# A change to a kernel

A Trainium2 kernel in Tile. Each change is traced through the code before it is run; then its result is given, and at the end why.

## The inputs

From the reference program:

~~~python
kernel_name = 'mk_sandwich_d2_jaxref_r8_c09c84'
~~~

The reference program's inputs, by name, type and shape:

~~~text
L0_attn_x: float32 [16, 512, 128]
L0_attn_w_qkv: float32 [3072, 128]
L0_attn_w_out: float32 [128, 1024]
L0_ffn_centroids: float32 [8, 128]
L0_ffn_ln_g: float32 [128]
L0_ffn_ln_b: float32 [128]
L0_ffn_w1: float32 [8, 128, 512]
L0_ffn_b1: float32 [8, 512]
L0_ffn_w2: float32 [8, 512, 128]
L0_ffn_b2: float32 [8, 128]
L1_attn_Wqkv: float32 [128, 384]
L1_attn_bqkv: float32 [384]
L1_attn_Wout: float32 [128, 128]
L1_attn_bout: float32 [128]
L1_ffn_W1: float32 [128, 512]
L1_ffn_b1: float32 [512]
L1_ffn_quantum_phases: float32 [512]
L1_ffn_quantum_weights_real: float32 [512]
L1_ffn_quantum_weights_imag: float32 [512]
L1_ffn_W2: float32 [512, 128]
L1_ffn_b2: float32 [128]
~~~

## The kernel

This version passes the check below. Parts that the changes do not touch are left out, as marked.

~~~python
import math
from contextlib import ExitStack
import numpy as np
import concourse.bass as bass
import concourse.tile as tile
from concourse import mybir
from concourse._compat import with_exitstack
from concourse.masks import make_identity
F32 = mybir.dt.float32
I32 = mybir.dt.int32
F32R = mybir.dt.float32r
BF16 = mybir.dt.bfloat16
AF = mybir.ActivationFunctionType
ALU = mybir.AluOpType
AX = mybir.AxisListType
PSUM = bass.MemoryType.PSUM
AFTER = mybir.DependencyInfo(mybir.DependencyClass.Sync, mybir.DependencyReason.DATA)
DRAM = bass.MemoryType.DRAM
P = 128
B, T, C = 16, 512, 128
NTB = T // P
NT = B * NTB
LN_EPS = 1e-5
RMS_EPS = 1e-6
H0, D0, WIN = 16, 64, 32
QT = 64
KW = QT + WIN
NEG = -1e30
# ... lines 29 to 37 stand in the diff
TWO_PI = 2.0 * math.pi
INV_2PI = 1.0 / TWO_PI
ROUND = 12582912.0
PI_A = 6.28125
PI_B = TWO_PI - PI_A
PI_IN = 3.1415925
TURN = 6.283185
def constants():
    t = np.arange(T, dtype=np.float32)
    def angles(d):
        inv = (1.0 / np.float32(10000.0) ** (np.arange(0, d, 2, dtype=np.float32) / np.float32(d))).astype(np.float32)
        return np.outer(t, inv).astype(np.float32).T
    a = angles(D0)
    rope0 = np.tile(np.stack([np.cos(a), np.sin(a)], 1), (4, 1, 1))
    a = angles(D1)
    rope1 = np.stack([np.cos(a), np.sin(a)], 1)
    rope1 = np.tile(np.repeat(rope1, H1 // 4, 0), (8, 1, 1))
    q, k = np.arange(QT)[:, None], np.arange(KW)[None, :]
    inside = (k >= q) & (k <= q + WIN)
    mask = np.stack([inside & (k + QT * i >= WIN) for i in range(T // QT)], 1)
    mask = np.where(mask, 0.0, NEG).reshape(QT, NTB, 2, KW).transpose(0, 2, 1, 3)
# ... lines 59 to 72 stand in the diff
        self.tc, self.nc, self.a = tc, tc.nc, a
        self.keep = ctx.enter_context(tc.tile_pool(name="keep", bufs=1))
        self.small = ctx.enter_context(tc.tile_pool(name="small", bufs=3))
    def const(self, shape, name, dtype=F32):
        return self.keep.tile(shape, dtype, name=name, tag=name)
def per_token(ap, n=P):
    return ap.unsqueeze(2).to_broadcast([ap.shape[0], ap.shape[1], n])
def stats(net, x4, name):
    nc, k = net.nc, x4.shape[1]
    st = net.small.tile([P, k, 6], F32, name=f"st_{name}", tag="st")
# ... lines 83 to 87 left out
def coeffs(net, mv, mul, add, name, r=None, nm=None):
    nc, k = net.nc, mv.shape[1]
    v = net.small.tile([P, k], F32, name=f"v_{name}", tag="cv")
    if r is None:
        r = net.small.tile([P, k], F32, name=f"r_{name}", tag="cr")
        nm = net.small.tile([P, k], F32, name=f"nm_{name}", tag="cnm")
    nc.vector.tensor_scalar(v, mv[:, :, 1], mul, add, op0=ALU.mult, op1=ALU.add)
    nc.gpsimd.tensor_tensor(r, v, net.mhalf[:, 0:1].to_broadcast([P, k]), ALU.pow)
    nc.vector.scalar_tensor_tensor(nm, mv[:, :, 0], -1.0, r, op0=ALU.mult, op1=ALU.mult)
    return r, nm
def scaled(net, out4, x4, r, nm):
    for j in range(x4.shape[1]):
        net.nc.vector.tensor_scalar(
            out4[:, j, :], x4[:, j, :], r[:, j : j + 1], nm[:, j : j + 1], op0=ALU.mult, op1=ALU.add
        )
def normed(net, pool, x4, name, mul=1.0, add=LN_EPS):
    r, nm = coeffs(net, stats(net, x4, name), mul, add, name)
    z = pool.tile([P, x4.shape[1], C], F32, name=f"z_{name}", tag="z")
# ... lines 106 to 110 left out
def normed_in(net, x4, name, out, scale=None, mul=1.0, add=LN_EPS):
# ... lines 112 to 120 left out
    nc.vector.tensor_scalar(v, mv[:, :, 1], mul, add, op0=ALU.mult, op1=ALU.add)
    r = net.small.tile([P, k], F32, name=f"r_{name}", tag="cr")
    nc.gpsimd.tensor_tensor(r, v, net.mhalf[:, 0:1].to_broadcast([P, k]), ALU.pow)
    yield 2
    nm = net.small.tile([P, k], F32, name=f"nm_{name}", tag="cnm")
    nc.vector.scalar_tensor_tensor(nm, mv[:, :, 0], -1.0, r, op0=ALU.mult, op1=ALU.mult)
    for j in range(k):
        if scale:
            scale(out[:, j, :], x4[:, j, :], r[:, j : j + 1], nm[:, j : j + 1])
        else:
            nc.gpsimd.tensor_scalar(
                out[:, j, :], x4[:, j, :], r[:, j : j + 1], nm[:, j : j + 1], op0=ALU.mult, op1=ALU.add
            )
def run_due(tasks, now):
    for task in list(tasks):
        if task[0] <= now:
            lag = next(task[1], None)
            if lag is None:
                tasks.remove(task)
            else:
                task[0] = now + lag
def transposed(net, psum, z4, name, tag):
    ps = psum.tile([P, T], F32, name=f"tp_{name}", tag=tag)
    for j in range(z4.shape[1]):
        net.nc.tensor.transpose(ps[:, j * P : (j + 1) * P], z4[:, j, :], net.ident)
    return ps
def setup(net):
    nc, a = net.nc, net.a
    net.x = []
    for b in range(B):
        xb = net.const([P, NTB, C], f"x{b}")
        net.x.append(xb)
    net.load_x = lambda b: nc.sync.dma_start(out=net.x[b], in_=a["L0_attn_x"][b].rearrange("(j p) d -> p j d", p=P))
    net.load_x(0)
    net.ident = net.const([P, P], "ident")
    make_identity(nc, net.ident)
    net.mhalf = net.const([P, 1], "mhalf")
    nc.gpsimd.memset(net.mhalf, -0.5)
    net.ones = net.const([P, P], "ones")
    nc.gpsimd.memset(net.ones, 1.0)
    net.zr = net.const([P, B, NTB], "zr")
# ... lines 162 to 168 stand in the diff
    at = 0
    net.col_at = {}
    for key, n in (
        ("L0_ffn_b1", E * FC), ("L1_ffn_b1", FC), ("L1_ffn_quantum_phases", FC),
        ("L1_ffn_quantum_weights_real", FC), ("L1_ffn_quantum_weights_imag", FC),
        ("L0_ffn_ln_g", 1), ("L0_ffn_ln_b", 1), ("L0_ffn_centroids", E),
    ):
        src = a[key]
        if key == "L0_ffn_b1":
# ... lines 178 to 180 left out
        nc.scalar.dma_start(out=rows[at : at + n, :], in_=src)
        net.col_at[key] = (at, n)
        at += n
    net.cols = net.const([P, P], "pcol")
    with net.tc.tile_pool(name="ps_setup", bufs=1, space=PSUM) as ps:
        pt = ps.tile([P, P], F32, name="pt_cols")
        nc.tensor.transpose(pt, rows, net.ident)
        nc.vector.tensor_copy(net.cols, pt)
    def col(key):
        i, n = net.col_at[key]
        return net.cols[:, i : i + n]
    net.col = col
def windowed_attention(net):
    nc, tc, a = net.nc, net.tc, net.a
    NU, NP, NC = 2 * B, H0 // 4, H0 * D0 // P
    HALF = D0 // 2
    with ExitStack() as ctx:
        wp = ctx.enter_context(tc.tile_pool(name="w0", bufs=1))
        rope = wp.tile([P, 2, T], F32, name="rope0")
        nc.scalar.dma_start(out=rope, in_=a["c_rope0"])
        mask = wp.tile([P, 2, NTB, KW], BF16, name="mask0")
        eye = wp.tile([P, P], BF16, name="eye0")
        nc.vector.tensor_copy(eye, net.ident)
        wqk = wp.tile([P, 2, NG, 2, P], F32, name="wqk")
        wv = wp.tile([P, H0 * D0], F32, name="wv")
        wo = wp.tile([P, NC, C], F32, name="wo0")
        with tc.tile_pool(name="wload", bufs=1) as lp, tc.tile_pool(name="ps_w", bufs=2, space=PSUM) as ps:
# ... lines 208 to 210 left out
            raw = lp.tile([P, 2 * NG, 2, C], F32, name="raw_qk")
# ... lines 212 to 220 left out
            for g in range(NG):
                pt = ps.tile([P, 2, 2, P], F32, name=f"pw_{g}", tag="pw")
# ... lines 223 to 226 left out
            for g in range(NC // 4):
                pt = ps.tile([P, 4, P], F32, name=f"pwv_{g}", tag="pw")
# ... lines 229 to 231 left out
            for g in range(NC // 4):
                pt = ps.tile([P, 4, P], F32, name=f"pwo_{g}", tag="pw")
# ... lines 234 to 245 left out
        tok = ctx.enter_context(tc.tile_pool(name="tok0", bufs=2))
        rp = ctx.enter_context(tc.tile_pool(name="turn0", bufs=2))
        up = ctx.enter_context(tc.tile_pool(name="unit0", bufs=2))
        sp = ctx.enter_context(tc.tile_pool(name="s0", bufs=3))
        dp = ctx.enter_context(tc.tile_pool(name="far0", bufs=3, space=DRAM))
        ps_s = ctx.enter_context(tc.tile_pool(name="ps0_s", bufs=1, space=PSUM))
        ps_q = ctx.enter_context(tc.tile_pool(name="ps0_q", bufs=1, space=PSUM))
        ps_x = ctx.enter_context(tc.tile_pool(name="ps0_x", bufs=3, space=PSUM))
        ps_o = ctx.enter_context(tc.tile_pool(name="ps0_o", bufs=1, space=PSUM))
        xnT, ao, oT, pairs, tasks = {}, {}, {}, {}, []
        def by_scalar(out, x, r, nm):
            nc.scalar.activation(out, x, AF.Identity, bias=nm, scale=r)
        def prepare(b):
# ... lines 259 to 261 left out
            pz = transposed(net, ps_x, z, f"a{b}", "x")
# ... lines 263 to 266 left out
        def project(u, kind, g):
            b, half = divmod(u, 2)
            n = f"{u}_{kind}_{g}"
            ps = ps_q.tile([P, 2, T], F32, name=f"pq_{n}", tag="q")
# ... lines 271 to 278 left out
            far = dp.tile([2, 2, 2, HALF, T], F32, name=f"far_{n}", tag="far")
# ... lines 280 to 283 left out
            at = kind * WIN
# ... lines 285 to 288 left out
        def values(u, j):
            b, half = divmod(u, 2)
            pv = ps_x.tile([P, T], F32, name=f"pv_{u}_{j}", tag="x")
            nc.tensor.matmul(
                pv, lhsT=xnT[b][:, WIN + j * P : WIN + (j + 1) * P], rhs=wv[:, half * T : (half + 1) * T],
                start=True, stop=True,
            )
            nc.scalar.copy(v_odd[u % 2][:, j, :], pv)
            if j == NTB - 1:
                odd, even = v_odd[u % 2], v_even[u % 2]
                nc.sync.dma_start(out=even[:64, 1:, :], in_=odd[64:, : NTB - 1, :])
                nc.sync.dma_start(out=even[64 : 64 + WIN, :, :], in_=odd[:WIN, :, :])
                nc.sync.dma_start(out=even[WIN:64, 0, :], in_=odd[P - WIN :, NTB - 1, :])
        def score(n):
# ... lines 303 to 305 left out
            for c in range(2):
                for r in range(2):
                    at = slice(64 * r, 64 * r + 64)
# ... lines 309 to 312 left out
            for j in range(NTB):
                for c in range(2):
                    t = j * P + c * 64
                    for r in range(2):
                        at = slice(64 * r, 64 * r + 64)
# ... lines 318 to 339 left out
        def turn(n):
            pr = pairs[n]
            prT = sp.tile([P, 2, 2, NTB, QT], F32, name=f"prT_{n}", tag="prT")
            pt = [ps_x.tile([P, 2, NTB, QT], F32, name=f"pt_{n}_{c}", tag="x") for c in range(2)]
            for r in range(2):
                for j in range(NTB):
                    for c in range(2):
                        at = slice(QT * c, QT * c + QT)
# ... lines 348 to 351 left out
        def products(n):
            u, p = divmod(n, NP)
            prT = pairs.pop(n)
            if p == 0:
                oT[u] = up.tile([P, NP, T], F32, name=f"oT_{u}", tag="oT")
            po = ps_o.tile([P, T], F32, name=f"po_{n}", tag="o")
            for j in range(NTB):
                for c in range(2):
                    v = (v_even, v_odd)[c][u % 2]
                    t = j * P + c * 64
                    for r in range(2):
                        at = (2 * p + r) * D0
                        nc.tensor.matmul(
                            po[D0 * r : D0 * r + D0, t : t + 64], lhsT=v[:KW, j, at : at + D0],
                            rhs=prT[:KW, c, r, j, :], start=True, stop=True,
                        )
            nc.vector.tensor_copy(oT[u][:, p, :], po)
        def project_out(u, part):
            b, half = divmod(u, 2)
            pf = ps_x.tile([P, 2, C], F32, name=f"pf_{u}_{part}", tag="x")
            o = oT[u]
            for i in range(2):
                j = 2 * part + i
# ... lines 375 to 379 left out
            if half == 0 and part == 0:
                ao[b] = tok.tile([P, NTB, C], F32, name=f"ao_{b}", tag="ao")
            to = ao[b][:, 2 * part : 2 * part + 2, :]
            if half == 0:
                nc.scalar.copy(to, pf)
            else:
                nc.vector.tensor_tensor(to, to, pf, ALU.add)
        def close(b):
            xb, o = net.x[b], ao.pop(b)
            yield 1
            yield from normed_in(net, o, f"ao{b}", o)
            nc.gpsimd.tensor_tensor(xb, xb, o, ALU.add)
            yield 1
            mv = stats(net, xb, f"e{b}")
            yield 1
            coeffs(net, mv, 1.0, LN_EPS, f"y{b}", net.yr[:, b, :], net.ynm[:, b, :])
            coeffs(net, mv, 1.0 + LN_EPS, LN_EPS * LN_EPS, f"ez{b}", net.zr[:, b, :], net.znm[:, b, :])
            yield 1
# ... lines 398 to 403 stand in the diff
            nc.scalar.activation(
# ... lines 405 to 418 stand in the diff
            for n in range(-NP - 2, NP * (NU + 2) + 16):
                u, p = divmod(n, NP)
                if 0 <= n - 1 < NP * NU:
                    weigh(n - 1)
                if 0 <= n < NP * NU:
                    score(n)
                ahead, k = divmod(n + NP + 2, NP)
                if ahead < NU:
                    kind, g = ((1, 0), (0, 0), (1, 1), (0, 1))[k]
                    task = project(ahead, kind, g)
                    tasks.append([n + next(task), task])
                if 0 <= u + 1 < NU and p >= 2:
                    values(u + 1, p - 1)
                if p == 0 and 0 <= u - 2 < NU:
                    project_out(u - 2, 1)
                    if u % 2:
                        tasks.append([n, close((u - 2) // 2)])
                if 0 <= n - 2 < NP * NU:
                    products(n - 2)
                if 0 <= n - 1 < NP * NU:
                    turn(n - 1)
                if 0 <= u + 1 < NU and p % 2:
                    values(u + 1, p // 2 * 3)
                if p == 2 and 0 <= u - 1 < NU:
                    project_out(u - 1, 0)
                if p == 0 and u % 2 and (u + 3) // 2 < B:
# ... lines 445 to 605 stand in the diff
    KR = 6 * D1
    with ExitStack() as ctx:
        wp = ctx.enter_context(tc.tile_pool(name="w1", bufs=1))
        raw = wp.tile([P, 3, H1, D1], F32, name="raw1")
        nc.sync.dma_start(out=raw, in_=a["L1_attn_Wqkv"].rearrange("c (s h d) -> c s h d", s=3, h=H1))
        rope = wp.tile([P, 2, T], F32, name="rope1")
        nc.scalar.dma_start(out=rope, in_=a["c_rope1"])
        w = wp.tile([P, 2, 2, 2, 2, HD, HQ], F32, name="wqk1")
        for half in range(2):
            for kind in range(2):
                of = raw[:, kind, :, half * HD : half * HD + HD].rearrange("c (z s r) d -> c r z d s", z=2, r=2)
                for r in range(2):
                    for z in range(2):
                        nc.vector.tensor_copy(w[:, half, kind, r, z], of[:, r, z])
        bias = wp.tile([P, 2], F32, name="bias1")
        bq = a["L1_attn_bqkv"].rearrange("(k z s r d o) -> k r z d s o", k=3, z=2, s=HQ, r=2, o=1)
        for half in range(2):
            for kind in range(2):
                for r in range(2):
                    for z in range(2):
                        at = ((kind * 2 + r) * 2 + z) * HD * HQ
                        nc.scalar.dma_start(
                            out=bias[at : at + HD * HQ, half : half + 1],
                            in_=bq[kind, r, z, half * HD : half * HD + HD],
                        )
        vbias = wp.tile([P, 1, H1 * D1], F32, name="vbias")
        nc.sync.dma_start(
            out=vbias[:, 0, :], in_=a["L1_attn_bqkv"].rearrange("(o n) -> o n", o=1)[:, 2 * C :].to_broadcast([P, C])
        )
        wo = wp.tile([P, C], F32, name="wo1")
        nc.sync.dma_start(out=wo, in_=a["L1_attn_Wout"])
        bout = wp.tile([P, 1, C], F32, name="bout")
        nc.sync.dma_start(
            out=bout[:, 0, :], in_=a["L1_attn_bout"].rearrange("(o c) -> o c", o=1).to_broadcast([P, C])
        )
        ones_row = net.ones[: H1, :]
        qs = [wp.tile([P, HQ, T], F32R, name=f"qs{i}") for i in range(5)]
        ks = [wp.tile([P, HQ, T], F32R, name=f"ks{i}") for i in range(5)]
# ... lines 644 to 656 left out
        dp = ctx.enter_context(tc.tile_pool(name="far1", bufs=2, space=DRAM))
        tok = ctx.enter_context(tc.tile_pool(name="tok1", bufs=2))
        rp = ctx.enter_context(tc.tile_pool(name="rope1p", bufs=1))
        op = ctx.enter_context(tc.tile_pool(name="out1", bufs=1))
        up = ctx.enter_context(tc.tile_pool(name="unit1", bufs=2))
        ep = ctx.enter_context(tc.tile_pool(name="e1", bufs=12))
        ps_s = ctx.enter_context(tc.tile_pool(name="ps1_s", bufs=2, space=PSUM))
        ps_e = ctx.enter_context(tc.tile_pool(name="ps1_e", bufs=3, space=PSUM))
        ps_o = ctx.enter_context(tc.tile_pool(name="ps1_o", bufs=1, space=PSUM))
# ... lines 666 to 669 left out
        def arrive(b):
            xb = net.x[b]
            hb = tok.tile([P, NTB, C], F32, name=f"hb_{b}", tag="fo")
            for j in range(NTB):
                n = b * NTB + j
                nc.gpsimd.indirect_dma_start(
                    out=hb[:, j, :], out_offset=None, in_=net.back,
                    in_offset=bass.IndirectOffsetOnAxis(ap=net.slots[:, n : n + 1], axis=0),
# ... lines 678 to 689 left out
        def project(b):
# ... lines 691 to 693 left out
            pz = two_banks(f"tp_f{b}")[:, 0, :]
# ... lines 695 to 700 left out
            ps = two_banks(f"pqk_{b}")
# ... lines 702 to 800 left out
                e = ep.tile([P, T], F32, name=f"ex_{b}_{k}_{r}", tag="ex")
# ... lines 802 to 821 left out
            sc = op.tile([P, T * H1 // P], F32, name=f"sc_{b}", tag="sc")
# ... lines 823 to 829 left out
            far = dp.tile([H1, 1, T], F32, name=f"far_{b}", tag="far")
# ... lines 831 to 844 left out
        heaps, nms, outs, weights, tasks = {}, {}, [], [], []
# ... lines 846 to 869 left out
def sine_ffn(net, out):
    nc, tc, a = net.nc, net.tc, net.a
    with ExitStack() as ctx:
        wp = ctx.enter_context(tc.tile_pool(name="w2", bufs=1))
        w1 = wp.tile([P, FF], F32, name="w1f")
        nc.sync.dma_start(out=w1, in_=a["L1_ffn_W1"])
        w2 = wp.tile([P, FC, C], F32, name="w2f")
        nc.sync.dma_start(out=w2, in_=a["L1_ffn_W2"].rearrange("(f p) d -> p f d", p=P))
        b2 = wp.tile([P, C], F32, name="b2f")
        nc.sync.dma_start(out=b2, in_=a["L1_ffn_b2"].rearrange("(o c) -> o c", o=1).to_broadcast([P, C]))
        b1, theta = net.col("L1_ffn_b1"), net.col("L1_ffn_quantum_phases")
        wr, wi = net.col("L1_ffn_quantum_weights_real"), net.col("L1_ffn_quantum_weights_imag")
        def column(name):
            return wp.tile([P, FC], F32, name=name)
# ... lines 884 to 905 left out
        nc.vector.scalar_tensor_tensor(base, b1, 0.1, r, op0=ALU.mult, op1=ALU.add)
        nc.vector.tensor_scalar(base, base, INV_2PI, None, op0=ALU.mult)
        tok = ctx.enter_context(tc.tile_pool(name="tok2", bufs=3))
        hp = ctx.enter_context(tc.tile_pool(name="hidden2", bufs=2))
        up = ctx.enter_context(tc.tile_pool(name="unit2", bufs=5))
        ps_t = ctx.enter_context(tc.tile_pool(name="ps2_t", bufs=1, space=PSUM))
        ps_h = ctx.enter_context(tc.tile_pool(name="ps2_h", bufs=5, space=PSUM))
        ps_o = ctx.enter_context(tc.tile_pool(name="ps2_o", bufs=2, space=PSUM))
# ... lines 914 to 916 left out
        def enter(b):
# ... lines 918 to 920 left out
            pz = transposed(net, ps_t, z, f"g{b}", "t")
            zTs[b] = tok.tile([P, T], F32, name=f"zT2_{b}", tag="zT")
            nc.scalar.copy(zTs[b], pz)
        def hidden(b, f):
            u = f"{b}_{f}"
            if f == 0:
                hTs[b] = hp.tile([P, FC, T], F32, name=f"hT2_{b}", tag="hT")
            ph = ps_h.tile([P, T], F32, name=f"ph2_{u}", tag="h")
            nc.tensor.matmul(ph, lhsT=w1[:, f * P : (f + 1) * P], rhs=zTs[b], start=True, stop=True)
            turns = up.tile([P, T], F32, name=f"turns_{u}", tag="turns")
            nc.scalar.activation(turns, ph, AF.Identity, bias=base[:, f : f + 1], scale=0.1 * INV_2PI)
            yield 1
            whole = up.tile([P, T], F32, name=f"whole_{u}", tag="whole")
            nc.vector.tensor_scalar(whole, turns, ROUND, -ROUND, op0=ALU.add, op1=ALU.add)
            nc.gpsimd.tensor_tensor(turns, turns, whole, ALU.subtract)
            yield 1
            nc.scalar.activation(turns, turns, AF.Sin, scale=TURN)
            yield 1
            nc.vector.scalar_tensor_tensor(whole, turns, amp[:, f : f + 1], ph, op0=ALU.mult, op1=ALU.add)
            yield 1
            nc.scalar.activation(hTs[b][:, f, :], whole, AF.Relu, bias=b1[:, f : f + 1])
        def leave(b):
            xb, hT = net.x[b], hTs[b]
            po = ps_o.tile([P, NTB, C], F32, name=f"po2_{b}", tag="o")
            for j in range(NTB):
                for f in range(FC):
                    nc.tensor.matmul(
                        po[:, j, :], lhsT=hT[:, f, j * P : (j + 1) * P], rhs=w2[:, f, :],
                        start=(f == 0), stop=(f == FC - 1),
                    )
                yield 1
            o = tok.tile([P, NTB, C], F32, name=f"go_{b}", tag="go")
            nc.vector.tensor_tensor(o, po, b2.unsqueeze(1).to_broadcast([P, NTB, C]), ALU.add)
# ... lines 954 to 957 left out
        tasks = []
        with tc.manual_schedule():
            for now in range(-6, FC * B + 20):
                b, f = divmod(now, FC)
                if 0 <= b < B:
                    tasks.append([now, hidden(b, f)])
                for at, what in ((6, enter), (-FC - 4, leave)):
                    b, f = divmod(now + at, FC)
                    if f == 0 and 0 <= b < B:
                        tasks.append([now, what(b)])
                run_due(tasks, now)
            assert not tasks
@with_exitstack
# ... lines 971 to 978 stand in the diff
    for _ in attention:
        pass
    sine_ffn(net, out)
def kernel(**inputs):
    import concourse.bacc as bacc
    from concourse.bass_utils import run_bass_kernel_spmd as run
    nc = bacc.Bacc("TRN2", target_bir_lowering=False, num_devices=1)
    arrays, a = {}, {}
    for name, x in {**inputs, **constants()}.items():
        x = np.ascontiguousarray(x)
        arrays[f"in_{name}_dram"] = x
        a[name] = nc.dram_tensor(f"in_{name}_dram", x.shape, mybir.dt.from_np(x.dtype), kind="ExternalInput").ap()
    out = nc.dram_tensor("out_dram", (B, T, C), F32, kind="ExternalOutput").ap()
# ... lines 992 to 995 left out
~~~

## The check

Each version is built for the chip and then run in the instruction-level simulator with its race detector on. The run must end, and the outputs must be finite and agree with the reference within bounds. A version can fail by a data race, a semaphore race, a deadlock, NaN or inf, wrong values, a read of memory that it has not written, or a refusal by the build. The simulator fills memory that was never written with NaN and refuses most reads of bytes that still belong to an earlier tile. Tile gives a tile its slot at its first write; tiles of one tag take their slots in the order in which the code first writes them, while other ready work may be reordered; a deadlock over slots is found when the kernel is built. The race detector takes semaphore waits and drains, with what follows from them, as order. Queue order serves between TensorE's matmuls and transposes, except in the row-tile case below; on another engine it does not order a compute instruction's write after an earlier compute instruction's read, whatever the distance. It also counts as data races, when nothing orders them, two engines on one PSUM bank and 32-partition quadrant, reads included; two matmuls from different row tiles of one tiling mode into one bank and quadrant; and two Pool instructions in which different Q7 cores both read or both write the same 16 partitions, the cores being counted from each operand's start partition. A wait on an engine's compute instruction covers its earlier compute instructions. Most reads of SBUF or PSUM bytes last written under another tensor's name are refused, padding included.

## Change 1, to the kernel above

~~~diff
--- before.py
+++ after.py
@@ -29,9 +29,11 @@
 E, FF = 8, 512
 CAP = B * T // E
 FC = FF // P
-SHIFTS = list(range(27, -1, -3))
-NC0 = 3
-NCR = 7
+SHIFTS = list(range(29, 1, -3)) + [0]
+NR = len(SHIFTS)
+NCAND = 8
+HR = 32
+FAR = 3.4028234663852886e38
 H1, D1 = 16, 8
 NG, NJ, PADH = 4, 4, 32
 SCALE1 = D1 ** -0.5
@@ -59,14 +61,24 @@
     mask = np.concatenate([mask, mask])
     i = np.arange(P)
     tri = i[:, None] < i[None, :]
-    cand = [0xBFFFFFFF, 0x00000000, 0x40000000]
-    for s in SHIFTS:
-        cand += [j << s for j in range(1, NCR + 1)]
-    cand = np.tile(np.array(cand, np.uint32).view(np.int32), (P, 1))
+    c, g = i // B, i % B
+    u = (c.astype(np.uint32) << SHIFTS[0]).astype(np.uint32)
+    first = np.where(c == 0, 0, np.where(u >> 31, u ^ np.uint32(1 << 31), ~u))
+    steps = [first] + [np.where(c < 4, c, 0) << x if x == 0 else c << x for x in SHIFTS[1:]]
+    steps = np.stack(steps, 1).astype(np.uint32).view(np.int32)
+    cc = np.arange(NCAND)
+    weight = np.stack([np.where((cc > 0) & ((cc < 4) | (x > 0)), 2.0 ** x, 0.0) for x in SHIFTS])
+    weight = np.tile(weight.reshape(1, -1), (P, 1))
+    pick = c[:, None] == cc[None, :]
+    same = c[:, None] == c[None, :]
+    lower = same & (g[:, None] < g[None, :])
+    hr = np.tile(np.arange(HR)[None, :], (P, 1))
+    slot = i[:, None] + P * cc[None, :]
+    route = np.concatenate([weight, pick, same, lower, tri, hr, hr + 1, slot, i[:, None]], 1)
     f = np.float32
     return {
         "c_rope0": rope0.astype(f), "c_rope1": rope1.astype(f), "c_mask": mask.astype(f),
-        "c_tri": tri.astype(f), "c_cand": cand,
+        "c_steps": steps, "c_route": route.astype(f),
     }
 class Net:
     def __init__(self, ctx, tc, a):
@@ -162,7 +174,6 @@
     net.znm = net.const([P, B, NTB], "znm")
     net.yr = net.const([P, B, NTB], "yr")
     net.ynm = net.const([P, B, NTB], "ynm")
-    net.scores = net.const([P, E, NT], "scores")
     net.slots = net.const([P, NT], "slots", I32)
     rows = net.const([P, P], "prow")
     nc.gpsimd.memset(rows, 0.0)
@@ -398,6 +409,7 @@
             z = tok.tile([P, NTB, C], F32, name=f"z_e{b}", tag="z")
             for j in range(NTB):
                 by_scalar(z[:, j, :], xb[:, j, :], net.zr[:, b, j : j + 1], net.znm[:, b, j : j + 1])
+            nc.sync.dma_start(out=net.seen[b * T : b * T + T, :].rearrange("(j p) d -> p j d", p=P), in_=z)
             yield 2
             pz = transposed(net, ps_x, z, f"e{b}", "x")
             nT = tok.tile([P, T], F32, name=f"nT_{b}", tag="nT")
@@ -405,14 +417,11 @@
                 nT, pz, AF.Identity, bias=net.col("L0_ffn_ln_b"), scale=net.col("L0_ffn_ln_g")
             )
             yield 1
-            pe = ps_x.tile([P, NTB, E], F32, name=f"pe_{b}", tag="x")
-            for j in range(NTB):
-                nc.tensor.matmul(
-                    pe[:, j, :], lhsT=nT[:, j * P : (j + 1) * P], rhs=net.col("L0_ffn_centroids"), start=True, stop=True
-                )
-            nc.vector.tensor_copy(
-                net.scores[:, :, b * NTB : (b + 1) * NTB].rearrange("p e j -> p j e"), pe
-            )
+            pe = ps_x.tile([E, T], F32, name=f"pe_{b}", tag="x")
+            nc.tensor.matmul(pe, lhsT=net.col("L0_ffn_centroids"), rhs=nT, start=True, stop=True)
+            sc = tok.tile([E, T], F32, name=f"sc_{b}", tag="sc")
+            nc.vector.tensor_copy(sc, pe)
+            nc.sync.dma_start(out=net.scores[:, b, :], in_=sc)
         with tc.manual_schedule():
             for _ in prepare(0):
                 pass
@@ -445,161 +454,276 @@
                     tasks.append([n, prepare((u + 3) // 2)])
                 run_due(tasks, n)
             assert not tasks
-def assignment(net):
-    nc, tc, a = net.nc, net.tc, net.a
-    with ExitStack() as ctx:
-        kp = ctx.enter_context(tc.tile_pool(name="route", bufs=1))
-        rp = ctx.enter_context(tc.tile_pool(name="round", bufs=2))
-        ps = ctx.enter_context(tc.tile_pool(name="ps_route", bufs=2, space=PSUM))
-        cand = kp.tile([P, NC0 + NCR * len(SHIFTS)], I32, name="cand")
-        nc.sync.dma_start(out=cand, in_=a["c_cand"])
-        tri = kp.tile([P, P], F32, name="tri")
-        nc.sync.dma_start(out=tri, in_=a["c_tri"])
-        ones = kp.tile([P, E * NT], F32, name="ones_row")
-        nc.gpsimd.memset(ones, 1.0)
-        free = kp.tile([P, NT], F32, name="free")
-        nc.gpsimd.memset(free, 1.0)
-        take = kp.tile([P, E, NT], F32, name="take")
-        def reached(score, f, n, name):
-            cmp = rp.tile([P, n, NT], F32, name=f"cmp_{name}", tag=f"cmp{n}")
-            nc.vector.tensor_tensor(
-                cmp, score.unsqueeze(1).to_broadcast([P, n, NT]), f.unsqueeze(2).to_broadcast([P, n, NT]), ALU.is_ge
-            )
-            cnt = rp.tile([P, n], F32, name=f"cnt_{name}", tag=f"cnt{n}")
-            nc.vector.tensor_reduce(cnt, cmp, AX.X, ALU.add)
-            tot = ps.tile([P, n], F32, name=f"tot_{name}", tag="tot")
-            nc.tensor.matmul(tot, lhsT=net.ones, rhs=cnt, start=True, stop=True)
-            ok = rp.tile([P, n], F32, name=f"ok_{name}", tag=f"ok{n}")
-            got = rp.tile([P, 1], F32, name=f"got_{name}", tag="got")
-            nc.vector.tensor_scalar(ok, tot, float(CAP), None, op0=ALU.is_ge, op1=ALU.add, accum_out=got)
-            return got
-        def before(x, n, name):
-            inside = ps.tile([P, n], F32, name=f"in_{name}", tag="inside")
-            nc.tensor.matmul(inside, lhsT=tri, rhs=x, start=True, stop=True)
-            whole = ps.tile([P, n], F32, name=f"wh_{name}", tag="whole")
-            nc.tensor.matmul(whole, lhsT=net.ones, rhs=x, start=True, stop=True)
-            upto = rp.tile([P, n], F32, name=f"up_{name}", tag=f"upto{n}")
-            nc.vector.tensor_tensor_scan(upto, ones[:, :n], whole, 0.0, op0=ALU.mult, op1=ALU.add)
-            nc.vector.tensor_tensor(upto, upto, whole, ALU.subtract)
-            nc.vector.tensor_tensor(upto, upto, inside, ALU.add)
-            return upto
-        for e in range(E - 1):
-            own = net.scores[:, e, :]
-            gone = rp.tile([P, NT], F32, name=f"gone_{e}", tag="gone")
-            nc.vector.tensor_scalar(gone, free, -1.0, 3.4028234663852886e38, op0=ALU.add, op1=ALU.mult)
-            score = rp.tile([P, NT], F32, name=f"score_{e}", tag="score")
-            nc.vector.tensor_tensor(score, own, gone, ALU.add)
-            got = reached(score, cand[:, :NC0].bitcast(F32), NC0, f"{e}")
-            flip = rp.tile([P, 1], I32, name=f"flip_{e}", tag="flip")
-            nc.vector.tensor_scalar(flip, got, 2.0, -1.0, op0=ALU.is_ge, op1=ALU.add)
-            odd = rp.tile([P, 1], F32, name=f"odd_{e}", tag="odd")
-            nc.vector.scalar_tensor_tensor(odd, flip, -2.0, got, op0=ALU.mult, op1=ALU.add)
-            cur = rp.tile([P, 1], I32, name=f"cur_{e}", tag="cur")
-            nc.vector.tensor_scalar(cur, odd, -2.0, float(2 ** 30), op0=ALU.add, op1=ALU.mult)
-            for n, shift in enumerate(SHIFTS):
-                c = cand[:, NC0 + NCR * n : NC0 + NCR * (n + 1)]
-                f = rp.tile([P, NCR], I32, name=f"f_{e}_{n}", tag="f")
-                nc.vector.tensor_scalar(f, c, cur, flip, op0=ALU.bitwise_or, op1=ALU.bitwise_xor)
-                got = reached(score, f.bitcast(F32), NCR, f"{e}_{n}")
-                bits = rp.tile([P, 1], I32, name=f"bits_{e}_{n}", tag="bits")
-                nc.vector.tensor_scalar(bits, got, float(2 ** shift), None, op0=ALU.mult)
-                new = rp.tile([P, 1], I32, name=f"cur_{e}_{n}", tag="cur")
-                nc.vector.tensor_tensor(new, cur, bits, ALU.bitwise_or)
-                cur = new
-            least = rp.tile([P, 1], I32, name=f"least_{e}", tag="least")
-            nc.vector.tensor_tensor(least, cur, flip, ALU.bitwise_xor)
-            th = least.bitcast(F32)
-            above = rp.tile([P, NT], F32, name=f"above_{e}", tag="above")
-            n_above = rp.tile([P, 1], F32, name=f"n_above_{e}", tag="n_above")
-            nc.vector.scalar_tensor_tensor(above, own, th, free, op0=ALU.is_gt, op1=ALU.mult, accum_out=n_above)
-            equal = rp.tile([P, NT], F32, name=f"equal_{e}", tag="equal")
-            nc.vector.scalar_tensor_tensor(equal, own, th, free, op0=ALU.is_equal, op1=ALU.mult)
-            tot = ps.tile([P, 1], F32, name=f"tot_above_{e}", tag="tot")
-            nc.tensor.matmul(tot, lhsT=net.ones, rhs=n_above, start=True, stop=True)
-            open_ = rp.tile([P, 1], F32, name=f"open_{e}", tag="open")
-            nc.vector.tensor_scalar(open_, tot, -1.0, float(CAP), op0=ALU.mult, op1=ALU.add)
-            rank = before(equal, NT, f"eq{e}")
-            nc.vector.scalar_tensor_tensor(equal, rank, open_, equal, op0=ALU.is_lt, op1=ALU.mult)
-            nc.vector.tensor_tensor(take[:, e, :], above, equal, ALU.add)
-            nc.vector.tensor_tensor(free, free, take[:, e, :], ALU.subtract)
-        nc.vector.tensor_copy(take[:, E - 1, :], free)
-        flat = take.rearrange("p e n -> p (e n)")
-        place = before(flat, E * NT, "slot")
-        nc.vector.tensor_tensor(place, place, flat, ALU.mult)
-        slot = rp.tile([P, NT], F32, name="slot_f", tag="slot_f")
-        nc.vector.tensor_reduce(slot, place.rearrange("p (e n) -> p n e", e=E), AX.X, ALU.add)
-        nc.vector.tensor_copy(net.slots, slot)
 def experts(net):
     nc, tc, a = net.nc, net.tc, net.a
     HT = CAP // 2
+    NS = CAP // P
     with ExitStack() as ctx:
-        dp = ctx.enter_context(tc.tile_pool(name="dram_e", bufs=1, space=DRAM))
-        sent = dp.tile([B * T, C], F32, name="sent")
-        back = net.back
-        zp = ctx.enter_context(tc.tile_pool(name="ez", bufs=4))
-        assignment(net)
-        kp = ctx.enter_context(tc.tile_pool(name="ek", bufs=1))
-        wp = ctx.enter_context(tc.tile_pool(name="ew", bufs=3))
-        ep = ctx.enter_context(tc.tile_pool(name="ee", bufs=2))
-        b2 = kp.tile([P, E, C], F32, name="b2_all")
-        nc.sync.dma_start(
-            out=b2, in_=a["L0_ffn_b2"].rearrange("(o e) d -> o e d", o=1).to_broadcast([P, E, C])
-        )
-        scattered = []
-        for b in range(B):
-            z = zp.tile([P, NTB, C], F32, name=f"z_s{b}", tag="z")
-            for j in range(NTB):
-                nc.scalar.activation(
-                    z[:, j, :], net.x[b][:, j, :], AF.Identity,
-                    bias=net.znm[:, b, j : j + 1], scale=net.zr[:, b, j : j + 1],
+        kp = ctx.enter_context(tc.tile_pool(name="route", bufs=1))
+        fp = ctx.enter_context(tc.tile_pool(name="field", bufs=1))
+        dp = ctx.enter_context(tc.tile_pool(name="field2", bufs=2))
+        op = ctx.enter_context(tc.tile_pool(name="own", bufs=2))
+        rp = ctx.enter_context(tc.tile_pool(name="round", bufs=2))
+        wp = ctx.enter_context(tc.tile_pool(name="ew", bufs=2))
+        xp = ctx.enter_context(tc.tile_pool(name="ex", bufs=2))
+        ep = ctx.enter_context(tc.tile_pool(name="ee", bufs=1))
+        ps_c = ctx.enter_context(tc.tile_pool(name="ps_c", bufs=2, space=PSUM))
+        ps_r = ctx.enter_context(tc.tile_pool(name="ps_r", bufs=1, space=PSUM))
+        ps_i = ctx.enter_context(tc.tile_pool(name="ps_i", bufs=1, space=PSUM))
+        ps_t = ctx.enter_context(tc.tile_pool(name="ps_et", bufs=1, space=PSUM))
+        ps_h = ctx.enter_context(tc.tile_pool(name="ps_eh", bufs=2, space=PSUM))
+        ps_o = ctx.enter_context(tc.tile_pool(name="ps_eo", bufs=1, space=PSUM))
+        with tc.manual_schedule():
+            steps = kp.tile([P, NR], I32, name="steps")
+            nc.scalar.dma_start(out=steps, in_=a["c_steps"])
+            widths = [NR * NCAND, NCAND, P, P, P, HR, HR, NS, 1]
+            route = kp.tile([P, sum(widths)], F32, name="route_c")
+            nc.scalar.dma_start(out=route, in_=a["c_route"])
+            at = np.cumsum([0] + widths)
+            weight, pick, same, lower, tri, hr0, hr1, slot_no, row_no = (
+                route[:, at[i] : at[i + 1]] for i in range(len(widths))
+            )
+            owns = {}
+            def load_own(e):
+                owns[e] = op.tile([P, T], F32, name=f"own_{e}", tag="own")
+                nc.scalar.dma_start(
+                    out=owns[e],
+                    in_=net.scores[e].rearrange("(o b) t -> o b t", o=1).to_broadcast([NCAND, B, T]),
                 )
-            for j in range(NTB):
-                n = b * NTB + j
-                one = nc.gpsimd.indirect_dma_start(
-                    out=sent, out_offset=bass.IndirectOffsetOnAxis(ap=net.slots[:, n : n + 1], axis=0),
-                    in_=z[:, j, :], in_offset=None,
-                )
-                tc.declare_no_dep(one.ins, group="scatter", reason="rows of different tokens")
-                tc.add_to_no_dep_group("scatter", one.ins)
-                scattered.append(one.ins.name)
-        with tc.tile_pool(name="ps_et", bufs=2, space=PSUM) as ps_t, tc.tile_pool(
-            name="ps_eh", bufs=3, space=PSUM
-        ) as ps_h, tc.tile_pool(name="ps_eo", bufs=3, space=PSUM) as ps_o:
+            load_own(0)
+            load_own(1)
+            ones = fp.tile([P, T], F32, name="ones_row")
+            nc.gpsimd.memset(ones, 1.0)
+            gone = fp.tile([P, T], F32, name="gone")
+            nc.gpsimd.memset(gone, 0.0)
+            slots = kp.tile([P, NT], F32, name="slots_f")
+            nc.gpsimd.memset(slots, 0.0)
             b1 = net.col("L0_ffn_b1")
-            for e in range(E):
+            weights = {}
+            def load_weights(e):
                 w1 = wp.tile([P, FF], F32, name=f"w1_{e}", tag="w1")
                 nc.sync.dma_start(out=w1, in_=a["L0_ffn_w1"][e])
                 w2 = wp.tile([P, FC, C], F32, name=f"w2_{e}", tag="w2")
                 nc.sync.dma_start(out=w2, in_=a["L0_ffn_w2"][e].rearrange("(f p) d -> p f d", p=P))
-                for h in range(2):
-                    u = f"{e}_{h}"
-                    at = e * CAP + h * HT
-                    xe = ep.tile([P, HT // P, C], F32, name=f"xe_{u}", tag="xe")
-                    read = nc.sync.dma_start(out=xe, in_=sent[at : at + HT, :].rearrange("(j p) d -> p j d", p=P))
-                    for name in scattered:
-                        tc.add_manual_dep(read.ins, name, AFTER)
-                    pz = transposed(net, ps_t, xe, f"x{u}", "t")
-                    xT = ep.tile([P, HT], F32, name=f"xT_{u}", tag="xT")
-                    nc.vector.tensor_scalar(
-                        xT, pz, net.col("L0_ffn_ln_g"), net.col("L0_ffn_ln_b"), op0=ALU.mult, op1=ALU.add
+                b2 = wp.tile([P, 1, C], F32, name=f"b2_{e}", tag="b2")
+                nc.sync.dma_start(out=b2[:, 0, :], in_=a["L0_ffn_b2"][e : e + 1, :].to_broadcast([P, C]))
+                weights[e] = w1, w2, b2
+            def serve(e, take):
+                yield 1
+                pt = ps_r.tile([P, NTB, B], F32, name=f"pt_{e}", tag="r")
+                for q in range(NTB):
+                    nc.tensor.transpose(pt[:, q, :], take[:B, q * P : (q + 1) * P], net.ident[:B, :B])
+                tk = rp.tile([P, NT], F32, name=f"tk_{e}", tag="tk")
+                nc.scalar.copy(tk.rearrange("p (g q) -> p q g", q=NTB), pt)
+                yield 1
+                pc = ps_r.tile([P, 2, NT], F32, name=f"pc_{e}", tag="r")
+                nc.tensor.matmul(pc[:, 0, :], lhsT=tri, rhs=tk, start=True, stop=True)
+                nc.tensor.matmul(pc[:, 1, :], lhsT=net.ones, rhs=tk, start=True, stop=True)
+                upto = rp.tile([P, NT], F32, name=f"upto_{e}", tag="upto")
+                yield 1
+                nc.vector.tensor_tensor_scan(upto, ones[:, :NT], pc[:, 1, :], 0.0, op0=ALU.mult, op1=ALU.add)
+                rank = rp.tile([P, NT], F32, name=f"rank_{e}", tag="rank")
+                nc.vector.tensor_tensor(rank, upto, pc[:, 1, :], ALU.subtract)
+                yield 1
+                nc.vector.tensor_tensor(rank, rank, pc[:, 0, :], ALU.add)
+                nc.vector.scalar_tensor_tensor(rank, rank, 1.0, tk, op0=ALU.add, op1=ALU.mult)
+                yield 1
+                hi = rp.tile([P, NT], F32, name=f"hi_{e}", tag="hi")
+                nc.vector.tensor_scalar(
+                    hi, rank, 1.0 / HR, -1.0 / HR - 0.5 * (HR - 1) / HR, op0=ALU.mult, op1=ALU.add
+                )
+                nc.vector.tensor_scalar(hi, hi, ROUND, -ROUND, op0=ALU.add, op1=ALU.add)
+                lo = rp.tile([P, NT], F32, name=f"lo_{e}", tag="lo")
+                nc.vector.scalar_tensor_tensor(lo, hi, -float(HR), rank, op0=ALU.mult, op1=ALU.add)
+                is_lo = dp.tile([P, NT, HR], BF16, name=f"is_lo_{e}", tag="is_lo")
+                nc.gpsimd.tensor_tensor(
+                    is_lo, per_token(lo, HR), hr1.unsqueeze(1).to_broadcast([P, NT, HR]), ALU.subtract
+                )
+                nc.scalar.activation(is_lo, is_lo, AF.Square)
+                nc.scalar.activation(is_lo, is_lo, AF.Relu, bias=1.0, scale=-1.0)
+                is_hi = dp.tile([P, NT, HR], BF16, name=f"is_hi_{e}", tag="is_hi")
+                part = NT // 4
+                for i in range(4):
+                    n = slice(part * i, part * (i + 1))
+                    yield 1
+                    nc.vector.tensor_tensor(
+                        is_hi[:, n, :], per_token(hi[:, n], HR),
+                        hr0.unsqueeze(1).to_broadcast([P, part, HR]), ALU.is_equal
                     )
-                    hT = ep.tile([P, FC, HT], F32, name=f"hT_{u}", tag="hT")
-                    for f in range(FC):
-                        ph = ps_h.tile([P, HT], F32, name=f"ph_{u}_{f}", tag="h")
-                        nc.tensor.matmul(ph, lhsT=w1[:, f * P : (f + 1) * P], rhs=xT, start=True, stop=True)
+                    nc.scalar.activation(is_hi[:, n, :], is_hi[:, n, :], AF.Copy, scale=row_no)
+                yield 1
+                before = fp.tile([P, NS, NT], BF16, name=f"before_{e}", tag="before")
+                nc.vector.tensor_tensor(
+                    before, upto.unsqueeze(1).to_broadcast([P, NS, NT]), per_token(slot_no, NT), ALU.is_le
+                )
+                yield 1
+                nn = rp.tile([P, NS], F32, name=f"nn_{e}", tag="nn")
+                nc.vector.tensor_reduce(nn, before, AX.X, ALU.add)
+                nc.vector.scalar_tensor_tensor(tk, tk, float(e * CAP - 1), rank, op0=ALU.mult, op1=ALU.add)
+                pi = ps_i.tile([P, NS], F32, name=f"pi_{e}", tag="i")
+                for i in range(NT // 8):
+                    for n in range(8 * i, 8 * i + 8):
+                        for k in range(NTB):
+                            nc.tensor.matmul(
+                                pi[HR * k : HR * (k + 1), :], lhsT=is_lo[:, n, :], rhs=is_hi[:, n, k::NTB],
+                                start=(n == 0), stop=(n == NT - 1),
+                            )
+                    if i == 0:
+                        nc.gpsimd.tensor_tensor(slots, slots, tk, ALU.add)
+                    yield 1
+                idx = kp.tile([P, NS], I32, name=f"idx_{e}", tag=f"idx_{e}")
+                nc.vector.scalar_tensor_tensor(idx, nn, float(P), pi, op0=ALU.mult, op1=ALU.add)
+                while done[0] < e - 1:
+                    yield 1
+                xe = xp.tile([P, NS, C], F32, name=f"xe_{e}", tag="xe")
+                for i in range(NS):
+                    nc.gpsimd.indirect_dma_start(
+                        out=xe[:, i, :], out_offset=None, in_=net.seen,
+                        in_offset=bass.IndirectOffsetOnAxis(ap=idx[:, i : i + 1], axis=0),
+                    )
+                    if i % 2:
+                        yield 1
+                yield 3
+                fetched.append((e, xe))
+            fetched, done = [], [0]
+            def values():
+                pieces = 0
+                def piece(*args, **kw):
+                    nonlocal pieces
+                    nc.tensor.matmul(*args, **kw)
+                    pieces += 1
+                    return pieces % 3 == 0
+                for e in range(E):
+                    while not fetched:
+                        yield
+                    which, xe = fetched.pop(0)
+                    assert which == e
+                    w1, w2, b2 = weights[e]
+                    for h in range(2):
+                        u = f"{e}_{h}"
+                        pz = transposed(net, ps_t, xe[:, 4 * h : 4 * h + 4, :], f"x{u}", "t")
+                        xT = ep.tile([P, HT], F32, name=f"xT_{u}", tag="xT")
                         nc.scalar.activation(
-                            hT[:, f, :], ph, AF.Gelu_apprx_tanh, bias=b1[:, e * FC + f : e * FC + f + 1]
+                            xT, pz, AF.Identity, bias=net.col("L0_ffn_ln_b"), scale=net.col("L0_ffn_ln_g")
                         )
-                    ho = ep.tile([P, HT // P, C], F32, name=f"ho_{u}", tag="ho")
-                    for j in range(HT // P):
-                        po = ps_o.tile([P, C], F32, name=f"po_{u}_{j}", tag="o")
+                        yield
+                        hT = ep.tile([P, FC, HT], F32, name=f"hT_{u}", tag="hT")
                         for f in range(FC):
-                            nc.tensor.matmul(
-                                po, lhsT=hT[:, f, j * P : (j + 1) * P], rhs=w2[:, f, :],
-                                start=(f == 0), stop=(f == FC - 1),
+                            ph = ps_h.tile([P, HT], F32, name=f"ph_{u}_{f}", tag="h")
+                            for j in range(HT // P):
+                                if piece(
+                                    ph[:, j * P : (j + 1) * P], lhsT=w1[:, f * P : (f + 1) * P],
+                                    rhs=xT[:, j * P : (j + 1) * P], start=True, stop=True,
+                                ) and j < HT // P - 1:
+                                    yield
+                            nc.scalar.activation(
+                                hT[:, f, :], ph, AF.Gelu_apprx_tanh, bias=b1[:, e * FC + f : e * FC + f + 1]
                             )
-                        nc.vector.tensor_tensor(ho[:, j, :], po, b2[:, e, :], ALU.add)
-                    nc.scalar.dma_start(out=back[at : at + HT, :].rearrange("(j p) d -> p j d", p=P), in_=ho)
+                        po = ps_o.tile([P, HT // P, C], F32, name=f"po_{u}", tag="o")
+                        for j in range(HT // P):
+                            for f in range(FC):
+                                if piece(
+                                    po[:, j, :], lhsT=hT[:, f, j * P : (j + 1) * P], rhs=w2[:, f, :],
+                                    start=(f == 0), stop=(f == FC - 1),
+                                ):
+                                    yield
+                        ho = ep.tile([P, HT // P, C], F32, name=f"ho_{u}", tag="ho")
+                        nc.vector.tensor_tensor(ho, po, b2.to_broadcast([P, HT // P, C]), ALU.add)
+                        at = e * CAP + h * HT
+                        nc.sync.dma_start(
+                            out=net.back[at : at + HT, :].rearrange("(j p) d -> p j d", p=P), in_=ho
+                        )
+                    done[0] += 1
+                    if e + 2 < E:
+                        load_weights(e + 2)
+            load_weights(0)
+            load_weights(1)
+            tasks, now = [], 0
+            worker = values()
+            def count(score, f, name):
+                hit = dp.tile([P, T], BF16, name=f"hit_{name}", tag="hit")
+                cnt = rp.tile([P, 1], F32, name=f"cnt_{name}", tag="cnt")
+                nc.vector.tensor_scalar(hit, score, f.bitcast(F32), None, op0=ALU.is_ge, op1=ALU.add, accum_out=cnt)
+                tot = ps_c.tile([P, NCAND], F32, name=f"tot_{name}", tag="tot")
+                nc.tensor.matmul(tot, lhsT=cnt.to_broadcast([P, P]), rhs=pick, start=True, stop=True)
+                return tot
+            score = owns[0]
+            for e in range(E - 1):
+                f, cur = steps[:, 0:1], None
+                pre = None
+                for r in range(NR):
+                    name = f"{e}_{r}"
+                    tot = count(score, f, name)
+                    if r:
+                        new = rp.tile([P, 1], I32, name=f"cur_{name}", tag="cur")
+                        nc.vector.tensor_tensor(new, cur, bits, ALU.bitwise_xor)
+                        cur = new
+                    if r == 0:
+                        if e + 1 < E - 1:
+                            pre = dp.tile([P, T], F32, name=f"pre_{e}", tag="pre")
+                            nc.gpsimd.tensor_tensor(pre, owns.pop(e + 1), gone, ALU.add)
+                    run_due(tasks, now)
+                    next(worker)
+                    now += 1
+                    enough = rp.tile([P, NCAND], F32, name=f"enough_{name}", tag="enough")
+                    got = rp.tile([P, 1], F32, name=f"got_{name}", tag="got")
+                    nc.vector.scalar_tensor_tensor(
+                        enough, tot, float(CAP), weight[:, NCAND * r : NCAND * (r + 1)], op0=ALU.is_ge, op1=ALU.mult,
+                        accum_out=got,
+                    )
+                    bits = rp.tile([P, 1], I32, name=f"bits_{name}", tag="bits")
+                    if r == 0:
+                        nc.vector.tensor_scalar(bits, got, -2.0 ** 31, None, op0=ALU.add)
+                        flip = rp.tile([P, 1], I32, name=f"flip_{name}", tag="flip")
+                        nc.vector.tensor_scalar(
+                            flip, bits, 31, 1, op0=ALU.arith_shift_right, op1=ALU.logical_shift_right
+                        )
+                        cur = flip
+                    else:
+                        nc.vector.tensor_scalar(bits, got, 1.0, None, op0=ALU.mult)
+                    f = rp.tile([P, 1], I32, name=f"f_{name}", tag="f")
+                    if r + 1 < NR:
+                        nc.vector.tensor_scalar(
+                            f, steps[:, r + 1 : r + 2], bits, cur, op0=ALU.bitwise_xor, op1=ALU.bitwise_xor
+                        )
+                    else:
+                        nc.vector.tensor_tensor(f, cur, bits, ALU.bitwise_xor)
+                th = f.bitcast(F32)
+                n2 = rp.tile([P, 2], F32, name=f"n2_{e}", tag="n2")
+                above = fp.tile([P, T], F32, name=f"above_{e}", tag="above")
+                nc.vector.tensor_scalar(above, score, th, None, op0=ALU.is_gt, op1=ALU.add, accum_out=n2[:, 0:1])
+                equal = fp.tile([P, T], F32, name=f"equal_{e}", tag="equal")
+                nc.vector.tensor_scalar(equal, score, th, None, op0=ALU.is_equal, op1=ALU.add, accum_out=n2[:, 1:2])
+                pn = ps_c.tile([P, 1], F32, name=f"pn_{e}", tag="tot")
+                nc.tensor.matmul(pn, lhsT=same, rhs=n2[:, 0:1], start=True, stop=False)
+                nc.tensor.matmul(pn, lhsT=lower, rhs=n2[:, 1:2], start=False, stop=True)
+                upto = fp.tile([P, T], F32, name=f"upto_eq{e}", tag="upto_eq")
+                nc.vector.tensor_tensor_scan(upto, ones, equal, 0.0, op0=ALU.mult, op1=ALU.add)
+                if pre is not None:
+                    nc.vector.scalar_tensor_tensor(pre, above, -FAR, pre, op0=ALU.mult, op1=ALU.add)
+                open_ = rp.tile([P, 1], F32, name=f"open_{e}", tag="open")
+                nc.vector.tensor_scalar(open_, pn, -1.0, float(CAP), op0=ALU.mult, op1=ALU.add)
+                nc.vector.scalar_tensor_tensor(equal, upto, open_, equal, op0=ALU.is_le, op1=ALU.mult)
+                if pre is not None:
+                    nc.vector.scalar_tensor_tensor(pre, equal, -FAR, pre, op0=ALU.mult, op1=ALU.add)
+                    score = pre
+                nc.gpsimd.tensor_tensor(above, above, equal, ALU.add)
+                take = fp.tile([P, T], F32, name=f"take_{e}", tag="take")
+                nc.scalar.activation(take, above, AF.Copy, scale=-FAR)
+                nc.gpsimd.tensor_tensor(gone, gone, take, ALU.add)
+                tasks.append([now, serve(e, above)])
+                if e + 2 < E - 1:
+                    load_own(e + 2)
+            rest = fp.tile([P, T], F32, name="rest", tag="equal")
+            nc.vector.tensor_scalar(rest, gone, 0.0, None, op0=ALU.is_equal)
+            tasks.append([now + NR, serve(E - 1, rest)])
+            going = True
+            while tasks or going:
+                run_due(tasks, now)
+                for _ in range(2):
+                    going = next(worker, "done") is None
+                now += 1
+            nc.vector.tensor_copy(net.slots, slots)
 def full_attention(net):
     nc, tc, a = net.nc, net.tc, net.a
     HS, HQ, HD = H1 // 2, H1 // 4, D1 // 2
@@ -971,8 +1095,11 @@
 def sandwich(ctx: ExitStack, tc: tile.TileContext, a: dict, out: bass.AP):
     net = Net(ctx, tc, a)
     setup(net)
+    far = ctx.enter_context(tc.tile_pool(name="dram", bufs=1, space=DRAM))
+    net.seen = far.tile([B * T, C], F32, name="seen")
+    net.scores = far.tile([E, B, T], F32, name="scores")
+    net.back = far.tile([B * T, C], F32, name="back")
     windowed_attention(net)
-    net.back = ctx.enter_context(tc.tile_pool(name="dram", bufs=1, space=DRAM)).tile([B * T, C], F32, name="back")
     attention = full_attention(net)
     next(attention)
     experts(net)
~~~

### Trace

1. Hunks in order.
- Constants: `SHIFTS`, `NR`, `NCAND`, `HR`, `FAR` replace the candidate counts.
- `constants()`: `c_steps` [128, NR] and `c_route` replace `c_cand` and `c_tri`.
- `setup`: SBUF `net.scores` goes.
- `close`: z is also sent to DRAM `net.seen`; `pe` becomes [E, T], goes through `sc` (pool `tok`) to DRAM `net.scores`.
- `assignment` goes; `experts` is rewritten with new pools, generators `serve` and `values`, and gathers instead of scatters.
- `sandwich`: `seen`, `scores` and `back` are made before `windowed_attention`.

2. Constants. `range(29, 1, -3)` gives 29, 26, …, 2, ten values; with 0 appended NR = 11. The digits cover bits 31–29 down to 4–2, then 1–0, and the last round zeroes candidates c ≥ 4 in both steps and weight. Route widths 88+8+128·3+32+32+8+1 = 545 match the nine concatenated blocks in order.

3. Do the search bits give the right float? In round 0, c = 4 gives key 0x80000000, float +0; c = 1 gives ~0x20000000 = 0xDFFFFFFF, about -3.7e19; c = 7 gives 0x60000000. `got` is the digit times 2^29, and `bits` = got - 2^31 fits int32 exactly. `flip` is (bits >> 31) >> 1, 0x7FFFFFFF for negatives and 0 otherwise. Then f = step ^ bits ^ flip is ~key or key ^ 2^31. In round 1 `new` = flip ^ bits is the prefix, and later rounds xor in the next digit. NaN candidates would need top digit 0, but all free scores exceed -3.7e19, so the digit is at least 1. Both pointer scalars are I32, as the Trainium skill asks of two [P, 1] scalars (VectorE scalar operands).

4. Count layout. `own` has partition c·16+b through a broadcast [8, 16, T] source into a [128, 512] tile; the bias load of the kernel, [4, 4, 1] into [16, 1], uses the same kind of shape split. The matmul with `cnt` broadcast and `pick` gives each partition the eight totals. A candidate is at least CAP exactly for a prefix of digits, so the sum of equal weights is the digit. `accum_out` is F32 although `hit` is BF16.

5. Ties. `same` sums the above-counts, `lower` the equal-counts of earlier batches; `upto` is inclusive and `is_le` against `open_` admits the first open tokens in token order. Both matmuls form one start/stop group in one bank. `pre` for e+1 is own + gone (takes through e-1) minus FAR times above and equal. A taken token sits near -FAR, never twice, so no infinity. At e = 6 `pre` is None; `score` is not needed again. `rest` is gone == 0, and -0 additions leave 0.

6. Slots of `own`, bufs 2: own_0 and own_1 loaded first; own_{e+2} is loaded at the end of e, when own_e was last read as score (e = 0) or by `pre_{e-1}`. Loads stop at own_6. `above` has one slot; `serve(e, above)` transposes it one tick after start, eleven ticks before the next write in code. `equal` is reused by `rest` after its last reader. No cycle.

7. `serve`, numeric. `tk[p, g·4+q]` is token n·128+p. `rank` is one-based or 0. `hi`: rank 1 gives -0.484, rounded to 0; rank 32 gives 0.484, 0; rank 33 gives 0.516, 1; rank 0 gives -0.516, -1, matching no hr0. `lo` is 1..32, matched against hr1; squares in BF16 stay 0 or at least 1, so Relu(1-x) is one-hot. Row numbers to 127 are exact in BF16. `pi[32k + lo, i]` takes hi = 4i+k, so slot = 128i + partition, the same as `slot_no`. `nn` counts the columns with cumulative count ≤ slot, which is the column. idx = 128·nn + p, and `seen` rows are b·512+j·128+p. `slots` gets e·1024-1+rank once per token.

8. PSUM groups of `pi`. Four quadrants open groups at once in one bank, each with its own start at n = 0. The Trainium skill's PSUM page makes zero regions bank × written quadrants, so groups in different quadrants are independent. K is 128 rows each, so these are column tiles, not row tiles. `pc`, `ph` and `po` finish each group before the next starts in that bank.

9. Banks: ps_c 2, ps_r 1, ps_i 1, ps_t 1, ps_h 2, ps_o 1, eight in all. The removed expert pools also held 2+3+3 = 8 after `next(attention)`, so the open attention generator holds none there.

10. Overlap of serves. One serve runs about 20 ticks to idx, the next starts 11 later. `pi_e` lives ticks 12–20, `pi_{e+1}` starts near 23. `before` is read by tick 12, rewritten near 22. `is_lo`, `is_hi`, `tk`, `nn` have two slots and at most two live. `r` is written pt, then pc a tick later after `tk` reads it; pc is last read by tick 4. No interleaved holding.

11. Can the generators hang? `xe` has two slots; `while done[0] < e - 1` holds the gather until expert e-2 is finished in code. e = 7 waits for done ≥ 6, and `values` advances through fetched experts 0..5 in the main loop and the tail. `load_weights(e + 2)` follows the last use of weights e. `next(worker)` without a default cannot end early, as expert 7 is fetched only in the tail. After it ends, "done" makes `going` false. The loop closes.

12. DRAM order. `seen` and `scores` are Tile tiles, written by DMA in `close` for all b, then read whole or by e; no dependency is waived now, so Tile tracks them and waits on completion. All 8192 rows and all [8, 16, 512] scores are written before the reads. `back` keeps its name for `arrive`.

13. Operand legality. GpSimd operands (`slots`, `is_lo`, `gone`, `pre`, `above`) are all SBUF and start at partition 0. Vector instructions take one PSUM tensor at most: `tot`+`weight`, `ones`+`pc`, `nn`+`pi`. Scalar `Copy` with a [128,1] scale and Relu with immediate bias 1.0 are forms that the ScalarE page admits; how the builder takes a float bias is not printed.

14. Space. New expert pools in KiB: about 3 in route, 13 in field, 22 in field2, 4 own, 4 round, 9 ew, 8 ex, 14 ee, near 77, against about 60 before. With keep (~36) and the printed attention tiles (~88, ten of them 8 KiB qs and ks) this comes near 201 of about 208. Lines 644 to 656 are left out, and where the first yield falls is not shown, so the total cannot be formed. `ee` at one buffer suggests a budget, but proves nothing.

15. Weighing. No printed line gives a fault. The riskiest new access is the gather from `net.seen` through `idx`, closed by `nn` and `pi` rebuilding exactly the row that the z DMA wrote. What stays open is SBUF space and builder details of operand forms. The forecast is a pass, with a build refusal as the main alternative.

Verdict before the run: it passes the check (chance of passing: 75 in 100).

### Result

The version passed the check.

## Why change 1 passed

A near version deadlocked:

~~~text
DeadlockException: Deadlock detected!
Tile is_lo_1_15054 (needed by I-15055, InstTensorTensor from kernel.py::541) is waiting for a slot of tag 'is_lo' of pool 'field' (bufs=1); all of that tag's slots are held by is_lo_0_14643.
Tile is_hi_1_15058 (needed by I-15105, InstTensorTensor from kernel.py::551) is waiting for a slot of tag 'is_hi' of pool 'field' (bufs=1); all of that tag's slots are held by is_hi_0_14647.
If the tiles on a line above must be live at the same time, raise bufs= for their tag or give some of them another tag.
  line 1118, in kernel: with tile.TileContext(nc) as tc:
~~~

From that version to this one (the hunks that bear on the fault; 10 others are left out):

~~~diff
--- before.py
+++ after.py
@@ -538,5 +536,5 @@
                 lo = rp.tile([P, NT], F32, name=f"lo_{e}", tag="lo")
                 nc.vector.scalar_tensor_tensor(lo, hi, -float(HR), rank, op0=ALU.mult, op1=ALU.add)
-                is_lo = fp.tile([P, NT, HR], BF16, name=f"is_lo_{e}", tag="is_lo")
+                is_lo = dp.tile([P, NT, HR], BF16, name=f"is_lo_{e}", tag="is_lo")
                 nc.gpsimd.tensor_tensor(
                     is_lo, per_token(lo, HR), hr1.unsqueeze(1).to_broadcast([P, NT, HR]), ALU.subtract
@@ -544,5 +542,5 @@
                 nc.scalar.activation(is_lo, is_lo, AF.Square)
                 nc.scalar.activation(is_lo, is_lo, AF.Relu, bias=1.0, scale=-1.0)
-                is_hi = fp.tile([P, NT, HR], BF16, name=f"is_hi_{e}", tag="is_hi")
+                is_hi = dp.tile([P, NT, HR], BF16, name=f"is_hi_{e}", tag="is_hi")
                 part = NT // 4
                 for i in range(4):
~~~

It holds because `is_lo` and `is_hi` now come from `dp` ("field2", `bufs=2`). Counting a serve's first resume as tick 1, it writes `is_lo` at tick 6 and `is_hi` at ticks 7 to 10, and reads both in eight matmul groups at ticks 12 to 19. The next serve starts eleven ticks later, so it writes `is_lo` at tick 17 and `is_hi` from tick 18 of the earlier serve. Two matmul groups are still unissued at the first of these writes and one at the second. The third serve's `is_lo`, at tick 28, is well clear, so two slots suffice.

The near version took both tiles from `fp` ("field", `bufs=1`). Its message says `is_lo_1_15054` and `is_hi_1_15058` wait for slots held by `is_lo_0_14643` and `is_hi_0_14647`. Under `tc.manual_schedule()` each engine keeps code order: serve 1's `is_hi` write stands on VectorE ahead of the next `hit` compare, whose matmul stands on TensorE ahead of serve 0's last matmul group, so the slot it needs is likely never freed. The rule is the message's: tiles that must be live at once need more `bufs` for their tag, or another tag for some of them. The ten other hunks between the two versions are not printed, and whether any of them is also needed is not run.

On a chip. No chip run of this version is shown, and a pass in the simulator leaves that open.

The trace in hindsight. The forecast was right. Step 10 decided it: two slots each, at most two tiles of each live.

False words:
- Step 2, "= 545": the widths it lists, 88+8+384+32+32+8+1, sum to 553; they still match the nine blocks.
- Step 7, "`pi[32k + lo, i]`": with `lo` 1..32 matched against `hr1`, the row is 32k + lo - 1, which is what makes the slot 128i + partition.
- Step 10, "pc is last read by tick 4": in its own numbering the scan is tick 4 and the add of `pc[:, 0, :]` is tick 5.
- Step 6, "eleven ticks before the next write": transposed at `now` 12, `above` next written at 22, so ten.
- Step 3, "NaN candidates would need top digit 0": positive NaN keys have top digit 7; such a candidate is tested only if 1024 scores are infinite, so the conclusion stands for finite scores.
- Step 14, "14 ee": `xT` 2, `hT` 8 and `ho` 2 KiB make 12, so its total is near 75. Its "about 60 before" is near 52 by the removed lines: `ez` 8, `ek` 4, `ew` 12 and `ee` 28.

Step 14 rested on left-out lines, step 13 left builder forms open; the pass settles both for the build.

To carry over. When staggered generators under a manual schedule share a tag, count in ticks from a tile's first write to its last read and compare that span with the start interval: where the span is longer, as 13 ticks against 11 here, and nothing holds the later write back in code, that write comes before the earlier tile's last read in code, and `bufs=` may have to be raised or some of the tiles given another tag.
